# A change to a kernel

A Trainium2 kernel in raw Bass. Each change is traced through the code before it is run; then its result is given, and at the end why.

## The inputs

From the reference program:

~~~python
kernel_name = 'mk_adj_preln_d1_adj_r2_8334d9'
_drawn_inputs = setup_inputs
def setup_inputs(seed: int=0):
    np.random.seed(seed)
    _w = jnp.asarray
    def _rec_inputs():
        import jax
        import jax.numpy as jnp
        _gk = jax.random.key(seed)
        x = -0.0005207 + 1.001 * jax.random.normal(jax.random.fold_in(_gk, 1), (16, 512, 128), jnp.float32)
        _a = jax.random.bernoulli(jax.random.fold_in(_gk, 2), 0.0078125, (16, 512, 512))
        _a = jnp.logical_or(_a, jnp.swapaxes(_a, -1, -2))
        _a = jnp.logical_or(_a, jnp.eye(512, dtype=bool))
        adj = _a.astype(jnp.int32)
        return (x, adj)
    x, adj = _rec_inputs()
    def _L0_gnn_setup():
        import jax, jax.numpy as jnp
        import numpy as np
        BS, N, D, R = (16, 256, 128, 2)
        key = jax.random.key(seed)
        ks = jax.random.split(key, 9)
        s = 1.0 / np.sqrt(D)
        return {'encoded_spans': jax.random.normal(ks[0], (BS, N, D), dtype=jnp.float32), 'w_rel1': jax.random.normal(ks[1], (R, D, D), dtype=jnp.float32) * s, 'w_root1': jax.random.normal(ks[2], (D, D), dtype=jnp.float32) * s, 'b1': jnp.zeros((D,), dtype=jnp.float32), 'w_rel2': jax.random.normal(ks[3], (R, D, D), dtype=jnp.float32) * s, 'w_root2': jax.random.normal(ks[4], (D, D), dtype=jnp.float32) * s, 'b2': jnp.zeros((D,), dtype=jnp.float32), 'aug_adj': jax.random.randint(ks[5], (BS, N, N), 0, 16, dtype=jnp.int64), 'punct_graph': jax.random.randint(ks[6], (BS, N, N), 0, 16, dtype=jnp.int64)}
    _L0_gnn_all = _L0_gnn_setup()
    _L0_gnn_in = {k: v for k, v in _L0_gnn_all.items() if k in ('w_rel1', 'w_root1', 'b1', 'w_rel2', 'w_root2', 'b2')}
    del _L0_gnn_all
    return {'x': x, 'adj': adj, 'L0_gnn_w_rel1': _L0_gnn_in['w_rel1'], 'L0_gnn_w_root1': _L0_gnn_in['w_root1'], 'L0_gnn_b1': _L0_gnn_in['b1'], 'L0_gnn_w_rel2': _L0_gnn_in['w_rel2'], 'L0_gnn_w_root2': _L0_gnn_in['w_root2'], 'L0_gnn_b2': _L0_gnn_in['b2']}
def setup_inputs(seed=0):
    import zlib
    import numpy as np
    out = dict(_drawn_inputs(seed))
    spreads = {'L0_gnn_b1': (0.0, 0.1), 'L0_gnn_b2': (0.0, 0.1)}
    factors = {}
    for name, (base, spread) in spreads.items():
        noise = np.random.default_rng([zlib.crc32(name.encode()), seed]).standard_normal(out[name].shape)
        drawn = base * np.exp(spread * noise) if base else spread * noise
        out[name] = jnp.asarray(drawn.astype(out[name].dtype))
    for name, factor in factors.items():
        out[name] = (out[name] * factor).astype(out[name].dtype)
    return out
~~~

## The kernel

This version passes the check below. Parts that the changes do not touch are left out, as marked.

~~~python
from contextlib import ExitStack
import concourse.bass as bass
from concourse import mybir
F32 = mybir.dt.float32
F32R = mybir.dt.float32r
BF16 = mybir.dt.bfloat16
I32 = mybir.dt.int32
ALU = mybir.AluOpType
ACT = mybir.ActivationFunctionType
P = 128
EPS = 1e-5
def graph_block_kernel(nc, x, adj, w_rel1, w_root1, b1, w_rel2, w_root2, b2, out):
    BATCHES, N, D = x.shape
    K = N // P
    assert D == P and N == K * P and K % 2 == 0
    ADJ, MASKS, TWO = 3, 5, 2
    PROMPT = 2
    WEIGHT_LOADS = 3
    EMPTY_REL, REL, ROOT = 0, 1, 2
    adj_rows = adj.rearrange("b (k p) j -> b p k j", p=P)
    x_rows = x.rearrange("b (k p) d -> b p k d", p=P)
    out_rows = out.rearrange("b (k p) d -> b p k d", p=P)
    rdeg_all = nc.dram_tensor("rdeg_all", [BATCHES, N], F32).ap()
    LAST = BATCHES - 1
    def has(b):
        return 0 <= b < BATCHES
    def columns(half):
        return slice(0, N) if half is None else slice(half * N // 2, (half + 1) * N // 2)
    def blocks(half):
        return slice(0, K) if half is None else slice(half * K // 2, (half + 1) * K // 2)
    def upto(b, half):
        return b + 1 if half is None else b + 1 + half
    with ExitStack() as ctx:
        def sb(name, shape, dt):
            return ctx.enter_context(nc.sbuf_tensor(name, shape, dt))
        def sbs(name, count, shape, dt):
            return [sb(f"{name}{i}", shape, dt) for i in range(count)]
        def psum(name, shape, dt):
            return ctx.enter_context(nc.psum_tensor(name, shape, dt))
        def sem(name):
            return ctx.enter_context(nc.semaphore(name))
        x_all = sb("x_all", [P, BATCHES * K, D], F32)
        adj_in = sbs("adj_in", ADJ, [P, K, N], I32)
        mask = sbs("mask", MASKS, [P, K, N], F32R)
        weights = sb("weights", [P, 2, 3, D], F32)
        weights_hi = sb("weights_hi", [P, 2, 2, D], F32R)
# ... lines 47 to 52 left out
        ones = sb("ones", [P, 1], BF16)
        ident = sb("ident", [P, P], F32)
        minus_half = sb("minus_half", [P, K], F32)
        minus_one = sb("minus_one", [P, K], F32)
        eps = sb("eps", [P, K], F32)
        block_stats = sbs("block_stats", TWO, [P, K, 6], F32)
        mean_var = sbs("mean_var", TWO, [P, K, 2], F32)
        var_eps = sbs("var_eps", TWO, [P, K], F32)
        neg_mean = sbs("neg_mean", TWO, [P, K], F32)
        rstd = sbs("rstd", TWO, [P, K], F32)
        shift = sbs("shift", TWO, [P, K], F32)
        h0 = sbs("h0", TWO, [P, K, D], F32)
        h0_hi = sbs("h0_hi", TWO, [P, K, D], F32R)
        h0_lo = sbs("h0_lo", TWO, [P, K, D], F32R)
        h0T_hi = sbs("h0T_hi", TWO, [P, N], F32R)
        h0T_lo = sbs("h0T_lo", TWO, [P, N], F32R)
        minus_h1_hi = sbs("minus_h1_hi", TWO, [P, K, D], F32R)
        minus_h1_lo = sbs("minus_h1_lo", TWO, [P, K, D], F32R)
        minus_h1T = sbs("minus_h1T", TWO, [P, N], F32)
        minus_h1T_hi = sbs("minus_h1T_hi", TWO, [P, N], F32R)
        minus_h1T_lo = sbs("minus_h1T_lo", TWO, [P, N], F32R)
        minus_h2T = sbs("minus_h2T", TWO, [P, N], F32)
        expT = [sb(f"expT_l{i}", [P, N], F32) for i in range(2)]
        nT = [sbs(f"nT_l{i}_", TWO, [P, N], F32) for i in range(2)]
        nT_hi = [sbs(f"nT_hi_l{i}_", TWO, [P, N], F32R) for i in range(2)]
        nT_lo = [sbs(f"nT_lo_l{i}_", TWO, [P, N], F32R) for i in range(2)]
        deg = sbs("deg", TWO, [P, K], F32)
        rdeg = sbs("rdeg", PROMPT, [P, K], F32)
        rdegT = sbs("rdegT", TWO, [K, P], F32)
        rdeg_row = sbs("rdeg_row", MASKS, [P, N], F32)
        out_sb = sbs("out_sb", TWO, [P, K, D], F32)
        agg_ps = [psum(f"agg_ps_l{i}", [P, N], F32) for i in range(2)]
        v_ps = [psum(f"v_ps_l{i}", [P, N], F32) for i in range(2)]
        h0T_ps = psum("h0T_ps", [P, N], F32)
        minus_h1_ps = psum("minus_h1_ps", [P, K, D], F32)
        minus_h2_ps = psum("minus_h2_ps", [P, K, D], F32)
        deg_ps = psum("deg_ps", [P, N], F32)
        x_loaded = [sem(f"x_loaded{i}") for i in range(BATCHES)]
        adj_loaded = [[sem(f"adj_loaded{i}_{half}") for half in range(2)] for i in range(ADJ)]
        out_stored = [sem(f"out_stored{i}") for i in range(TWO)]
        weights_loaded = [sem(f"weights_loaded_l{i}") for i in range(2)]
        constants_set = sem("constants_set")
        ident_zeroed = sem("ident_zeroed")
        var_eps_done = sem("var_eps_done")
        neg_mean_done = sem("neg_mean_done")
# ... lines 98 to 110 left out
        n_done = [sem(f"n_done_l{i}") for i in range(2)]
        n_hi_done = [sem(f"n_hi_done_l{i}") for i in range(2)]
        n_lo_done = [sem(f"n_lo_done_l{i}") for i in range(2)]
        exp_done = [sem(f"exp_done_l{i}") for i in range(2)]
        clipped_done = [sem(f"clipped_done_l{i}") for i in range(2)]
        h_done = [sem(f"h_done_l{i}") for i in range(2)]
        agg_done = [sem(f"agg_done_l{i}") for i in range(2)]
        linear_done = [sem(f"linear_done_l{i}") for i in range(2)]
        weights_hi_done = sem("weights_hi_done")
        weights_lo_done = sem("weights_lo_done")
        empty_relation_done = sem("empty_relation_done")
        bias_done = sem("bias_done")
        mask_done = sem("mask_done")
        block_stats_done = sem("block_stats_done")
        stats_done = sem("stats_done")
        deg_summed = sem("deg_summed")
        deg_done = sem("deg_done")
        deg_transposed = sem("deg_transposed")
        rdeg_done = sem("rdeg_done")
        rdeg_spread = sem("rdeg_spread")
        rdeg_row_done = sem("rdeg_row_done")
        rdeg_saved = [sem(f"rdeg_saved{i}") for i in range(TWO)]
        rdeg_row_loaded = [sem(f"rdeg_row_loaded{i}") for i in range(MASKS)]
        minus_bias_done = sem("minus_bias_done")
        h0_transposed = sem("h0_transposed")
        h1_transposed = sem("h1_transposed")
        h2_transposed = sem("h2_transposed")
        out_done = sem("out_done")
        def wait(eng, semaphore, count):
            if count > 0:
                eng.wait_ge(semaphore, count)
        def x_block(b, k):
            return x_all[:, b * K + k, :]
        def transfers(b, buffers):
            return len(range(b, PROMPT - 1, -buffers))
        block = ctx.enter_context(nc.Block())
        @block.sync
        def _(sp):
            def load_x(b):
                sp.dma_start(x_all[:, b * K:(b + 1) * K, :], x_rows[b]).then_inc(x_loaded[b], 16)
            def load_adj(b, half):
                wait(sp, mask_done, 2 * (b - ADJ + 1))
                sp.dma_start(adj_in[b % ADJ][:, blocks(half), :], adj_rows[b][:, blocks(half), :]
                             ).then_inc(adj_loaded[b % ADJ][half], 16)
            def load_weights(layer):
                rel, root, b = ((w_rel1, w_root1, b1), (w_rel2, w_root2, b2))[layer]
                sp.dma_start(weights[:, layer, EMPTY_REL:REL + 1, :], rel.rearrange("r d e -> d r e")
                             ).then_inc(weights_loaded[layer], 16)
                sp.dma_start(weights[:, layer, ROOT, :], root).then_inc(weights_loaded[layer], 16)
                sp.dma_start(bias_in[:, layer:layer + 1], b.rearrange("(p a) -> p a", a=1)
                             ).then_inc(weights_loaded[layer], 16)
            def store(b, half=None):
                sp.wait_ge(out_done, upto(b, half))
                sp.dma_start(out_rows[b][:, blocks(half), :], out_sb[b % TWO][:, blocks(half), :]
                             ).then_inc(out_stored[b % TWO], 16)
            def save_rdeg(b):
                sp.wait_ge(rdeg_done, b + 1)
                sp.dma_start(rdeg_all[b].rearrange("(c q) -> c q", q=P), rdegT[b % TWO][:]
                             ).then_inc(rdeg_saved[b % TWO], 16)
            def spread_rdeg(b):
                sp.wait_ge(rdeg_saved[b % TWO], 16 * transfers(b, TWO))
                wait(sp, n_done[1], b - MASKS + 1)
                sp.dma_start(rdeg_row[b % MASKS][:], rdeg_all[b:b + 1, :].to_broadcast([P, N])
                             ).then_inc(rdeg_row_loaded[b % MASKS], 16)
            def step(s):
                load_adj(s, 1)
                save_rdeg(s - 1)
                load_adj(s + 2, 0)
                load_x(s + 3)
                spread_rdeg(s - 1)
                store(s - 6)
            load_x(0)
            load_adj(0, 0)
            load_adj(0, 1)
# ... lines 185 to 254 left out
            for i in range(TWO):
                sp.wait_ge(out_stored[i], 16 * (BATCHES // TWO + (i == LAST % TWO)))
        @block.tensor
        def _(pe):
            def multiply_empty_relation(layer):
                pe.wait_ge(weights_loaded[layer], 16 * WEIGHT_LOADS)
                pe.wait_ge(constants_set, 1)
                wait(pe, bias_done, layer)
                nc.tensor.matmul(v_ps[1][:, layer:layer + 1], weights[:, layer, EMPTY_REL, :], zeros[:],
                                 start=True, stop=True).then_inc(empty_relation_done, 1)
            def raise_clock():
                pe.wait_ge(constants_set, 1)
                for i in range(28):
                    nc.tensor.transpose(deg_ps[:, i % K * P:(i % K + 1) * P], ident[:], ident[:])
            def aggregate_first_hi(half):
                if half == 0:
                    pe.wait_ge(h0_hi_half_done, 1)
                    pe.wait_ge(mask_done, 1)
                else:
                    pe.wait_ge(h0_hi_done, 1)
                    pe.wait_ge(mask_done, 2)
                for k in range(half * K // 2, (half + 1) * K // 2):
                    nc.tensor.matmul(agg_ps[0][:], h0_hi[0][:, k, :], mask[0][:, k, :], start=(k == 0), stop=False)
            def aggregate_hi(layer, b, h_hi, h_hi_done, half=None):
                bank = agg_ps[0] if half == 1 else agg_ps[layer]
                if half == 1:
                    pe.wait_ge(n_done[0], b + 1)
                else:
                    wait(pe, n_done[layer], b)
                pe.wait_ge(h_hi_done, b + 1)
                pe.wait_ge(mask_done, 2 * (b + 1))
                c = columns(half)
                for k in range(K):
                    nc.tensor.matmul(bank[:, c], h_hi[b % TWO][:, k, :], mask[b % MASKS][:, k, c],
                                     start=(k == 0), stop=False)
            def aggregate_lo(layer, b, h_lo, h_lo_done, half=None):
                bank = agg_ps[0] if half == 1 else agg_ps[layer]
                pe.wait_ge(h_lo_done, b + 1)
                c = columns(half)
                for k in range(K):
                    mm = nc.tensor.matmul(bank[:, c], h_lo[b % TWO][:, k, :], mask[b % MASKS][:, k, c],
                                          start=False, stop=(k == K - 1))
                mm.then_inc(agg_done[layer], 1)
            def root_hi(layer, b, hT_hi, hT_hi_done, half=None):
                if b == 0:
                    pe.wait_ge(weights_lo_done, layer + 1)
                    if layer == 1:
                        pe.wait_ge(bias_done, 2)
                bank = v_ps[0] if half == 1 else v_ps[layer]
                if half == 1:
                    pe.wait_ge(h_done[0], b + 1)
                else:
                    wait(pe, h_done[layer], b)
                pe.wait_ge(hT_hi_done, b + 1)
                c = columns(half)
                for w in (weights_hi, weights_lo):
                    nc.tensor.matmul(bank[:, c], w[:, layer, ROOT - REL, :], hT_hi[b % TWO][:, c],
                                     start=(w is weights_hi), stop=False)
            def root_lo(layer, b, hT_lo, hT_lo_done, half=None):
                bank = v_ps[0] if half == 1 else v_ps[layer]
                pe.wait_ge(hT_lo_done, b + 1)
                c = columns(half)
                nc.tensor.matmul(bank[:, c], weights_hi[:, layer, ROOT - REL, :], hT_lo[b % TWO][:, c],
                                 start=False, stop=False)
            def rel_hi(layer, b, half=None):
                bank = v_ps[0] if half == 1 else v_ps[layer]
                pe.wait_ge(n_hi_done[layer], upto(b, half))
                c = columns(half)
                for w in (weights_hi, weights_lo):
                    nc.tensor.matmul(bank[:, c], w[:, layer, 0, :], nT_hi[layer][b % TWO][:, c],
                                     start=False, stop=False)
            def rel_lo(layer, b, half=None):
                bank = v_ps[0] if half == 1 else v_ps[layer]
                pe.wait_ge(n_lo_done[layer], upto(b, half))
                c = columns(half)
                nc.tensor.matmul(bank[:, c], weights_hi[:, layer, 0, :], nT_lo[layer][b % TWO][:, c],
                                 start=False, stop=True).then_inc(linear_done[layer], 1)
            def sum_degrees(b):
                pe.wait_ge(mask_done, 2 * (b + 1))
                pe.wait_ge(constants_set, 1)
                wait(pe, rdeg_done, b)
                wait(pe, rdeg_row_done, min(b, PROMPT))
                halves = mask[b % MASKS][:].bitcast(BF16).rearrange("p k (j t) -> p k j t", t=2)
                for c in range(K):
                    for k in range(K):
                        mm = nc.tensor.matmul(deg_ps[:, c:c + 1], halves[:, k, c * P:(c + 1) * P, 1], ones[:],
                                              start=(k == 0), stop=(k == K - 1))
                mm.then_inc(deg_summed, 1)
            def transpose_degree(b):
                pe.wait_ge(deg_done, b + 1)
                nc.tensor.transpose(deg_ps[0:K, P:2 * P], deg[b % TWO][:], ident[:]).then_inc(deg_transposed, 1)
            def spread_first_rdeg(b):
                pe.wait_ge(rdeg_done, b + 1)
                for c in range(K):
                    mm = nc.tensor.transpose(deg_ps[:, c * P:(c + 1) * P],
                                             rdeg[b][:, c:c + 1].to_broadcast([P, P]), ident[:])
                mm.then_inc(rdeg_spread, 1)
            def transpose_h0(b):
                pe.wait_ge(constants_set, 1)
                pe.wait_ge(h0_done, b + 1)
                wait(pe, h0T_lo_done, b)
                for k in range(K):
                    mm = nc.tensor.transpose(h0T_ps[:, k * P:(k + 1) * P], h0[b % TWO][:, k, :], ident[:])
                mm.then_inc(h0_transposed, 1)
            def transpose_h1(b):
                pe.wait_ge(h_done[0], b + 1)
                wait(pe, h1_lo_done, b)
                for k in range(K):
                    mm = nc.tensor.transpose(minus_h1_ps[:, k, :], minus_h1T[b % TWO][:, k * P:(k + 1) * P], ident[:])
                mm.then_inc(h1_transposed, 1)
            def transpose_h2(b, half=None):
                bank = minus_h1_ps if half == 1 else minus_h2_ps
                pe.wait_ge(h_done[1], upto(b, half))
                if half == 1:
                    pe.wait_ge(h1_lo_done, b + 1)
                else:
                    wait(pe, out_done, b)
                for k in range(K)[blocks(half)]:
                    mm = nc.tensor.transpose(bank[:, k, :], minus_h2T[b % TWO][:, k * P:(k + 1) * P], ident[:])
                mm.then_inc(h2_transposed, 1)
            def step(s):
                sum_degrees(s)
                transpose_h0(s)
                aggregate_lo(0, s - 1, h0_lo, h0_lo_done)
                root_hi(1, s - 3, minus_h1T_hi, h1T_hi_done)
                transpose_degree(s)
                transpose_h2(s - 4)
                transpose_h1(s - 2)
                root_lo(1, s - 3, minus_h1T_lo, h1T_lo_done)
                root_hi(0, s - 1, h0T_hi, h0T_hi_done)
                rel_hi(1, s - 3)
                aggregate_hi(1, s - 2, minus_h1_hi, h1_hi_done)
                rel_lo(1, s - 3)
                rel_hi(0, s - 1)
                root_lo(0, s - 1, h0T_lo, h0T_lo_done)
                aggregate_lo(1, s - 2, minus_h1_lo, h1_lo_done)
                rel_lo(0, s - 1)
                aggregate_hi(0, s, h0_hi, h0_hi_done)
            raise_clock()
            sum_degrees(0)
            transpose_h0(0)
            aggregate_first_hi(0)
            spread_first_rdeg(0)
            aggregate_first_hi(1)
            multiply_empty_relation(0)
            aggregate_lo(0, 0, h0_lo, h0_lo_done)
            sum_degrees(1)
            root_hi(0, 0, h0T_hi, h0T_hi_done)
            transpose_h0(1)
            spread_first_rdeg(1)
            root_lo(0, 0, h0T_lo, h0T_lo_done)
            aggregate_hi(0, 1, h0_hi, h0_hi_done)
            multiply_empty_relation(1)
            sum_degrees(2)
            rel_hi(0, 0)
            aggregate_lo(0, 1, h0_lo, h0_lo_done)
            transpose_degree(2)
            rel_lo(0, 0)
            transpose_h0(2)
            aggregate_hi(0, 2, h0_hi, h0_hi_done)
            aggregate_lo(0, 2, h0_lo, h0_lo_done)
            root_hi(0, 1, h0T_hi, h0T_hi_done)
            transpose_h1(0)
            root_lo(0, 1, h0T_lo, h0T_lo_done)
            rel_hi(0, 1)
            aggregate_hi(1, 0, minus_h1_hi, h1_hi_done)
            rel_lo(0, 1)
            aggregate_lo(1, 0, minus_h1_lo, h1_lo_done)
            root_hi(1, 0, minus_h1T_hi, h1T_hi_done)
            sum_degrees(3)
            transpose_h0(3)
            transpose_degree(3)
            root_lo(1, 0, minus_h1T_lo, h1T_lo_done)
            rel_hi(1, 0)
            transpose_h1(1)
            root_hi(0, 2, h0T_hi, h0T_hi_done)
            rel_lo(1, 0)
            root_lo(0, 2, h0T_lo, h0T_lo_done)
            aggregate_hi(1, 1, minus_h1_hi, h1_hi_done)
            rel_hi(0, 2)
            aggregate_lo(1, 1, minus_h1_lo, h1_lo_done)
            rel_lo(0, 2)
            aggregate_hi(0, 3, h0_hi, h0_hi_done)
            for s in range(4, 14):
                step(s)
            sum_degrees(14)
            aggregate_lo(0, 13, h0_lo, h0_lo_done)
            root_hi(1, 11, minus_h1T_hi, h1T_hi_done)
            transpose_h2(10)
            transpose_degree(14)
            transpose_h1(12)
            transpose_h0(14)
            root_lo(1, 11, minus_h1T_lo, h1T_lo_done)
            root_hi(0, 13, h0T_hi, h0T_hi_done)
            rel_hi(1, 11)
            aggregate_hi(1, 12, minus_h1_hi, h1_hi_done)
            rel_lo(1, 11)
            rel_hi(0, 13)
            root_lo(0, 13, h0T_lo, h0T_lo_done)
            aggregate_lo(1, 12, minus_h1_lo, h1_lo_done)
            rel_lo(0, 13)
            sum_degrees(15)
            aggregate_hi(0, 14, h0_hi, h0_hi_done)
            root_hi(1, 12, minus_h1T_hi, h1T_hi_done)
            aggregate_lo(0, 14, h0_lo, h0_lo_done)
            transpose_degree(15)
            transpose_h0(15)
            transpose_h2(11)
            root_lo(1, 12, minus_h1T_lo, h1T_lo_done)
            rel_hi(1, 12)
            root_hi(0, 14, h0T_hi, h0T_hi_done)
            transpose_h1(13)
            rel_lo(1, 12)
            root_lo(0, 14, h0T_lo, h0T_lo_done)
            rel_hi(0, 14)
            aggregate_hi(1, 13, minus_h1_hi, h1_hi_done)
            rel_lo(0, 14)
            aggregate_lo(1, 13, minus_h1_lo, h1_lo_done)
            transpose_h2(12)
            aggregate_hi(0, 15, h0_hi, h0_hi_done)
            root_hi(1, 13, minus_h1T_hi, h1T_hi_done)
            aggregate_lo(0, 15, h0_lo, h0_lo_done)
            root_hi(0, 15, h0T_hi, h0T_hi_done)
# ... lines 478 to 508 left out
        def _(act):
            def round_h1(b):
                act.wait_ge(h1_transposed, b + 1)
                wait(act, agg_done[1], b - 1)
                nc.scalar.activation(minus_h1_hi[b % TWO][:], minus_h1_ps[:], ACT.Copy).then_inc(h1_hi_done, 1)
            def copy_first_rdeg(b):
                act.wait_ge(rdeg_spread, b + 1)
                nc.scalar.activation(rdeg_row[b][:], deg_ps[:], ACT.Copy).then_inc(rdeg_row_done, 1)
            def normalise_first(half):
                act.wait_ge(rstd_done, 1)
                for k in range(half * K // 2, (half + 1) * K // 2):
                    a = nc.scalar.activation(h0[0][:, k, :], x_block(0, k), ACT.Relu,
                                             bias=shift[0][:, k:k + 1], scale=rstd[0][:, k:k + 1])
                a.then_inc((h0_half_done, h0_done)[half], 1)
            def round_first_h0(half):
                act.wait_ge((h0_half_done, h0_done)[half], 1)
                nc.scalar.activation(h0_hi[0][:, blocks(half), :], h0[0][:, blocks(half), :], ACT.Copy
                                     ).then_inc((h0_hi_half_done, h0_hi_done)[half], 1)
            def normalise(b):
                act.wait_ge(rstd_done, b + 1)
                wait(act, h0_transposed, b - 1)
                wait(act, h0_lo_done, b - 1)
                for k in range(K):
                    a = nc.scalar.activation(h0[b % TWO][:, k, :], x_block(b, k), ACT.Relu,
                                             bias=shift[b % TWO][:, k:k + 1], scale=rstd[b % TWO][:, k:k + 1])
                a.then_inc(h0_done, 1)
            def round_h0(b):
                act.wait_ge(h0_done, b + 1)
                wait(act, agg_done[0], b - 1)
                nc.scalar.activation(h0_hi[b % TWO][:], h0[b % TWO][:], ACT.Copy).then_inc(h0_hi_done, 1)
            def round_h0T(b):
                act.wait_ge(h0_transposed, b + 1)
                wait(act, linear_done[0], b - 1)
                nc.scalar.activation(h0T_hi[b % TWO][:], h0T_ps[:], ACT.Copy).then_inc(h0T_hi_done, 1)
            def round_h1T(b):
                act.wait_ge(h_done[0], b + 1)
                wait(act, linear_done[1], b - 1)
                nc.scalar.activation(minus_h1T_hi[b % TWO][:], minus_h1T[b % TWO][:], ACT.Copy).then_inc(h1T_hi_done, 1)
            def round_n(layer, b, half=None):
                act.wait_ge(n_done[layer], upto(b, half))
                wait(act, linear_done[layer], b - 1)
                c = columns(half)
                nc.scalar.activation(nT_hi[layer][b % TWO][:, c], nT[layer][b % TWO][:, c], ACT.Copy
                                     ).then_inc(n_hi_done[layer], 1)
            def exp(layer, b, half=None):
                if b == 0:
                    act.wait_ge(bias_done, layer + 1)
                act.wait_ge(linear_done[layer], upto(b, half))
                c = columns(half)
                wait(act, h_done[layer], b)
                nc.scalar.activation(expT[layer][:, c], (v_ps[0] if half == 1 else v_ps[layer])[:, c], ACT.Exp, bias=bias[:, layer:layer + 1],
                                     scale=(1.0, -1.0)[layer]).then_inc(exp_done[layer], 1)
            def clip_exp(layer, b, half=None):
                act.wait_ge(exp_done[layer], upto(b, half))
                c = columns(half)
                nc.scalar.activation(expT[layer][:, c], expT[layer][:, c], ACT.Relu, bias=1.0, scale=-1.0
                                     ).then_inc(clipped_done[layer], 1)
            def round_weights(layer):
                act.wait_ge(weights_loaded[layer], 16 * WEIGHT_LOADS)
                nc.scalar.activation(weights_hi[:, layer, :, :], weights[:, layer, REL:ROOT + 1, :], ACT.Copy
                                     ).then_inc(weights_hi_done, 1)
            act.wait_ge(constants_set, 1)
            nc.scalar.activation(exp_of_zero[:], zeros[:], ACT.Exp)
            def step(s):
                round_h0T(s)
                round_n(1, s - 3)
                round_h0(s)
                round_h1(s - 2)
                round_n(0, s - 1)
                round_h1T(s - 2)
                normalise(s + 1)
                exp(1, s - 3)
                clip_exp(1, s - 3)
                exp(0, s - 1)
                clip_exp(0, s - 1)
# ... lines 584 to 670 left out
            clip_exp(1, LAST, 1)
        @block.vector
        def _(dve):
            def add_bias(layer):
                dve.wait_ge(empty_relation_done, layer + 1)
                nc.vector.tensor_tensor(bias[:, layer:layer + 1], v_ps[1][:, layer:layer + 1],
                                        bias_in[:, layer:layer + 1], ALU.add).then_inc(bias_done, 1)
                if layer == 0:
                    dve.wait_ge(bias_done, 1)
                    nc.vector.tensor_scalar(minus_bias[:], bias[:, 0:1], -1.0, None, ALU.mult).then_inc(minus_bias_done, 1)
            def rest_h1(b):
                dve.wait_ge(h1_hi_done, b + 1)
                wait(dve, agg_done[1], b - 1)
                nc.vector.tensor_tensor(minus_h1_lo[b % TWO][:], minus_h1_ps[:], minus_h1_hi[b % TWO][:].bitcast(F32), ALU.subtract
                                        ).then_inc(h1_lo_done, 1)
            def divide_by_degree(layer, b, half=None):
                dve.wait_ge(agg_done[layer], upto(b, half))
                if b < PROMPT:
                    dve.wait_ge(rdeg_row_done, b + 1)
                else:
                    dve.wait_ge(rdeg_row_loaded[b % MASKS], 16 * transfers(b, MASKS))
                wait(dve, n_lo_done[layer], b - 1)
                c = columns(half)
                nc.vector.tensor_tensor(nT[layer][b % TWO][:, c], (agg_ps[0] if half == 1 else agg_ps[layer])[:, c],
                                        rdeg_row[b % MASKS][:, c], ALU.mult).then_inc(n_done[layer], 1)
            def rest_last_n(half):
                dve.wait_ge(n_hi_done[1], upto(LAST, half))
                wait(dve, linear_done[1], LAST - 1)
                c = columns(half)
                nc.vector.tensor_tensor(nT_lo[1][LAST % TWO][:, c], nT[1][LAST % TWO][:, c],
                                        nT_hi[1][LAST % TWO][:, c].bitcast(F32), ALU.subtract).then_inc(n_lo_done[1], 1)
            def rest_h0T(b):
                dve.wait_ge(h0T_hi_done, b + 1)
                wait(dve, linear_done[0], b - 1)
                nc.vector.tensor_tensor(h0T_lo[b % TWO][:], h0T_ps[:], h0T_hi[b % TWO][:].bitcast(F32), ALU.subtract
                                        ).then_inc(h0T_lo_done, 1)
            def make_mask(b, half):
                dve.wait_ge(adj_loaded[b % ADJ][half], 16 * (b // ADJ + 1))
                wait(dve, agg_done[1], b - MASKS + 1)
                nc.vector.tensor_scalar(mask[b % MASKS][:, blocks(half), :], adj_in[b % ADJ][:, blocks(half), :],
                                        1.0, None, ALU.is_equal).then_inc(mask_done, 1)
            def statistics(b):
                dve.wait_ge(x_loaded[b], 16)
                wait(dve, stats_done, b - 1)
                for k in range(K):
                    bn = nc.vector.bn_stats(block_stats[b % TWO][:, k, :], x_block(b, k))
                bn.then_inc(block_stats_done, 1)
            def mean_and_variance(b):
                dve.wait_ge(block_stats_done, b + 1)
                wait(dve, rstd_done, b - 1)
                for k in range(K):
                    bn = nc.vector.bn_aggr(mean_var[b % TWO][:, k, :], block_stats[b % TWO][:, k, :])
                bn.then_inc(stats_done, 1)
            def minus_elu(layer, b, minus_hT, half=None):
                if b == 0 and layer == 0:
                    dve.wait_ge(minus_bias_done, 1)
                dve.wait_ge(clipped_done[layer], upto(b, half))
                c = columns(half)
                if layer == 0:
                    wait(dve, h1_transposed, b - 1)
                    wait(dve, h1T_lo_done, b - 1)
                else:
                    wait(dve, h2_transposed, b - 1)
                nc.vector.scalar_tensor_tensor(minus_hT[b % TWO][:, c], (v_ps[0] if half == 1 else v_ps[layer])[:, c],
                                               minus_bias[:] if layer == 0 else bias[:, 1:2], expT[layer][:, c],
                                               ALU.subtract, ALU.min, reverse0=(layer == 0)).then_inc(h_done[layer], 1)
            def clamp_degree(b):
                dve.wait_ge(deg_summed, b + 1)
                wait(dve, deg_transposed, b - TWO - PROMPT + 1)
                nc.vector.tensor_scalar(deg[b % TWO][:], deg_ps[:, 0:K], 1.0, None, ALU.max).then_inc(deg_done, 1)
            def invert_degree(b):
                if b < PROMPT:
                    dve.wait_ge(deg_done, b + 1)
                    nc.vector.reciprocal(rdeg[b][:], deg[b % TWO][:]).then_inc(rdeg_done, 1)
                else:
                    dve.wait_ge(deg_transposed, b - PROMPT + 1)
                    wait(dve, rdeg_saved[b % TWO], 16 * transfers(b - TWO, TWO))
                    nc.vector.reciprocal(rdegT[b % TWO][:], deg_ps[0:K, P:2 * P]).then_inc(rdeg_done, 1)
            def add_x(b, half=None):
                bank = minus_h1_ps if half == 1 else minus_h2_ps
                dve.wait_ge(h2_transposed, upto(b, half))
                wait(dve, out_stored[b % TWO], 16 * (b // TWO))
                nc.vector.tensor_tensor(out_sb[b % TWO][:, blocks(half), :],
                                        x_all[:, b * K:(b + 1) * K, :][:, blocks(half), :],
                                        bank[:, blocks(half), :], ALU.subtract).then_inc(out_done, 1)
            def step(s):
                mean_and_variance(s)
                divide_by_degree(1, s - 5)
                minus_elu(1, s - 6, minus_h2T)
                clamp_degree(s - 2)
                minus_elu(0, s - 4, minus_h1T)
                statistics(s + 1)
                invert_degree(s - 2)
                divide_by_degree(0, s - 3)
                make_mask(s - 1, 0)
                rest_h1(s - 4)
                add_x(s - 6)
                rest_h0T(s - 2)
                make_mask(s - 1, 1)
            statistics(0)
            mean_and_variance(0)
            make_mask(0, 0)
            make_mask(0, 1)
            statistics(1)
            clamp_degree(0)
            mean_and_variance(1)
            invert_degree(0)
            rest_h0T(0)
            make_mask(1, 0)
            make_mask(1, 1)
            statistics(2)
            clamp_degree(1)
            invert_degree(1)
            mean_and_variance(2)
            divide_by_degree(0, 0)
            add_bias(0)
            make_mask(2, 0)
            make_mask(2, 1)
            clamp_degree(2)
            rest_h0T(1)
            statistics(3)
            divide_by_degree(0, 1)
            mean_and_variance(3)
            invert_degree(2)
            add_bias(1)
            statistics(4)
            minus_elu(0, 0, minus_h1T)
            rest_h0T(2)
            mean_and_variance(4)
            statistics(5)
            rest_h1(0)
            make_mask(3, 0)
            make_mask(3, 1)
            mean_and_variance(5)
            divide_by_degree(1, 0)
            clamp_degree(3)
            minus_elu(0, 1, minus_h1T)
            statistics(6)
            invert_degree(3)
            divide_by_degree(0, 2)
            make_mask(4, 0)
            rest_h1(1)
            rest_h0T(3)
            make_mask(4, 1)
            mean_and_variance(6)
            divide_by_degree(1, 1)
            minus_elu(1, 0, minus_h2T)
            clamp_degree(4)
            minus_elu(0, 2, minus_h1T)
            statistics(7)
            add_x(0)
            invert_degree(4)
            divide_by_degree(0, 3)
            make_mask(5, 0)
            rest_h1(2)
            rest_h0T(4)
            make_mask(5, 1)
            for s in range(7, 14):
                step(s)
            divide_by_degree(1, 9)
            statistics(15)
            minus_elu(1, 8, minus_h2T)
            clamp_degree(12)
            minus_elu(0, 10, minus_h1T)
            invert_degree(12)
            mean_and_variance(14)
            divide_by_degree(0, 11)
            mean_and_variance(15)
            make_mask(13, 0)
            rest_h1(10)
            add_x(8)
            rest_h0T(12)
            make_mask(13, 1)
            divide_by_degree(1, 10)
            make_mask(14, 0)
            minus_elu(1, 9, minus_h2T)
            clamp_degree(13)
            minus_elu(0, 11, minus_h1T)
            invert_degree(13)
            make_mask(14, 1)
            divide_by_degree(0, 12)
            rest_h1(11)
            add_x(9)
            rest_h0T(13)
            make_mask(15, 0)
            divide_by_degree(1, 11)
            minus_elu(1, 10, minus_h2T)
            minus_elu(0, 12, minus_h1T)
            clamp_degree(14)
            make_mask(15, 1)
            divide_by_degree(0, 13)
            invert_degree(14)
            rest_h1(12)
            add_x(10)
            divide_by_degree(1, 12)
            minus_elu(1, 11, minus_h2T)
            rest_h0T(14)
            clamp_degree(15)
            invert_degree(15)
            minus_elu(0, 13, minus_h1T)
            divide_by_degree(0, 14)
            add_x(11)
            rest_h1(13)
            minus_elu(1, 12, minus_h2T)
            rest_h0T(15)
            add_x(12)
            divide_by_degree(1, 13)
            minus_elu(0, 14, minus_h1T)
            divide_by_degree(0, 15)
            rest_h1(14)
            minus_elu(1, 13, minus_h2T)
            divide_by_degree(1, 14)
            minus_elu(0, 15, minus_h1T)
            add_x(13)
            rest_h1(15)
            minus_elu(1, 14, minus_h2T)
            divide_by_degree(1, LAST, 0)
# ... lines 888 to 896 left out
        def _(pool):
# ... lines 898 to 901 left out
            nc.gpsimd.memset(zeros[:], 0.0)
            nc.gpsimd.memset(ident[:], 0.0).then_inc(ident_zeroed, 1)
            pool.wait_ge(ident_zeroed, 1)
            nc.gpsimd.affine_select(out=ident[:], in_=ident[:], compare_op=ALU.not_equal, fill=1.0, base=0,
                                    pattern=[[-1, P]], channel_multiplier=1).then_inc(constants_set, 1)
            def inverse_deviation(b):
# ... lines 908 to 920 left out
            def rest_h0(b):
                pool.wait_ge(h0_hi_done, b + 1)
                wait(pool, agg_done[0], b - 1)
                nc.gpsimd.tensor_tensor(h0_lo[b % TWO][:], h0[b % TWO][:], h0_hi[b % TWO][:].bitcast(F32),
                                        ALU.subtract).then_inc(h0_lo_done, 1)
            def rest_h1T(b):
                pool.wait_ge(h1T_hi_done, b + 1)
                wait(pool, linear_done[1], b - 1)
                nc.gpsimd.tensor_tensor(minus_h1T_lo[b % TWO][:], minus_h1T[b % TWO][:], minus_h1T_hi[b % TWO][:].bitcast(F32),
                                        ALU.subtract).then_inc(h1T_lo_done, 1)
            def rest_n(layer, b):
                pool.wait_ge(n_hi_done[layer], b + 1)
                wait(pool, linear_done[layer], b - 1)
                nc.gpsimd.tensor_tensor(nT_lo[layer][b % TWO][:], nT[layer][b % TWO][:],
                                        nT_hi[layer][b % TWO][:].bitcast(F32), ALU.subtract
                                        ).then_inc(n_lo_done[layer], 1)
            def rest_weights(layer):
                pool.wait_ge(weights_hi_done, layer + 1)
                nc.gpsimd.tensor_tensor(weights_lo[:, layer, :, :], weights[:, layer, REL:ROOT + 1, :],
                                        weights_hi[:, layer, :, :].bitcast(F32), ALU.subtract
                                        ).then_inc(weights_lo_done, 1)
            def step(s):
                rest_h0(s)
                rest_h1T(s - 2)
                inverse_deviation(s + 2)
                rest_n(1, s - 2)
                rest_n(0, s)
# ... lines 948 to 985 left out
_INS = ['x', 'adj', 'L0_gnn_w_rel1', 'L0_gnn_w_root1', 'L0_gnn_b1', 'L0_gnn_w_rel2', 'L0_gnn_w_root2', 'L0_gnn_b2']
def kernel(**inputs):
# ... lines 988 to 993 left out
    for name in _INS:
        a = _np.ascontiguousarray(inputs[name])
        arrays[f"in_{name}_dram"] = a
        args.append(nc.dram_tensor(f"in_{name}_dram", a.shape, _mybir.dt.from_np(a.dtype), kind="ExternalInput").ap())
    out = nc.dram_tensor("out_dram", inputs["x"].shape, _mybir.dt.float32, kind="ExternalOutput").ap()
# ... lines 999 to 1002 left out
~~~

## The check

Each version is built for the chip and then run in the instruction-level simulator with its race detector on. The run must end, and the outputs must be finite and agree with the reference within bounds. A version can fail by a data race, a semaphore race, a deadlock, NaN or inf, wrong values, a read of memory that it has not written, or a refusal by the build. The simulator fills memory that was never written with NaN and refuses most reads of bytes that still belong to an earlier tile.

## Change 1, to the kernel above

~~~diff
--- before.py
+++ after.py
@@ -77,7 +77,7 @@
         nT_hi = [sbs(f"nT_hi_l{i}_", TWO, [P, N], F32R) for i in range(2)]
         nT_lo = [sbs(f"nT_lo_l{i}_", TWO, [P, N], F32R) for i in range(2)]
         deg = sbs("deg", TWO, [P, K], F32)
-        rdeg = sbs("rdeg", PROMPT, [P, K], F32)
+        rdeg = sbs("rdeg", TWO, [P, K], F32)
         rdegT = sbs("rdegT", TWO, [K, P], F32)
         rdeg_row = sbs("rdeg_row", MASKS, [P, N], F32)
         out_sb = sbs("out_sb", TWO, [P, K, D], F32)
@@ -125,8 +125,9 @@
         stats_done = sem("stats_done")
         deg_summed = sem("deg_summed")
         deg_done = sem("deg_done")
-        deg_transposed = sem("deg_transposed")
+        rdeg_transposed = sem("rdeg_transposed")
         rdeg_done = sem("rdeg_done")
+        rdegT_done = sem("rdegT_done")
         rdeg_spread = sem("rdeg_spread")
         rdeg_row_done = sem("rdeg_row_done")
         rdeg_saved = [sem(f"rdeg_saved{i}") for i in range(TWO)]
@@ -164,7 +165,7 @@
                 sp.dma_start(out_rows[b][:, blocks(half), :], out_sb[b % TWO][:, blocks(half), :]
                              ).then_inc(out_stored[b % TWO], 16)
             def save_rdeg(b):
-                sp.wait_ge(rdeg_done, b + 1)
+                sp.wait_ge(rdegT_done, b - PROMPT + 1)
                 sp.dma_start(rdeg_all[b].rearrange("(c q) -> c q", q=P), rdegT[b % TWO][:]
                              ).then_inc(rdeg_saved[b % TWO], 16)
             def spread_rdeg(b):
@@ -332,22 +333,22 @@
             def sum_degrees(b):
                 pe.wait_ge(mask_done, 2 * (b + 1))
                 pe.wait_ge(constants_set, 1)
-                wait(pe, rdeg_done, b)
                 wait(pe, rdeg_row_done, min(b, PROMPT))
+                wait(pe, rdegT_done, b - PROMPT)
                 halves = mask[b % MASKS][:].bitcast(BF16).rearrange("p k (j t) -> p k j t", t=2)
                 for c in range(K):
                     for k in range(K):
                         mm = nc.tensor.matmul(deg_ps[:, c:c + 1], halves[:, k, c * P:(c + 1) * P, 1], ones[:],
                                               start=(k == 0), stop=(k == K - 1))
                 mm.then_inc(deg_summed, 1)
-            def transpose_degree(b):
-                pe.wait_ge(deg_done, b + 1)
-                nc.tensor.transpose(deg_ps[0:K, P:2 * P], deg[b % TWO][:], ident[:]).then_inc(deg_transposed, 1)
+            def transpose_rdeg(b):
+                pe.wait_ge(rdeg_done, b + 1)
+                nc.tensor.transpose(deg_ps[0:K, P:2 * P], rdeg[b % TWO][:], ident[:]).then_inc(rdeg_transposed, 1)
             def spread_first_rdeg(b):
                 pe.wait_ge(rdeg_done, b + 1)
                 for c in range(K):
                     mm = nc.tensor.transpose(deg_ps[:, c * P:(c + 1) * P],
-                                             rdeg[b][:, c:c + 1].to_broadcast([P, P]), ident[:])
+                                             rdeg[b % TWO][:, c:c + 1].to_broadcast([P, P]), ident[:])
                 mm.then_inc(rdeg_spread, 1)
             def transpose_h0(b):
                 pe.wait_ge(constants_set, 1)
@@ -377,7 +378,7 @@
                 transpose_h0(s)
                 aggregate_lo(0, s - 1, h0_lo, h0_lo_done)
                 root_hi(1, s - 3, minus_h1T_hi, h1T_hi_done)
-                transpose_degree(s)
+                transpose_rdeg(s)
                 transpose_h2(s - 4)
                 transpose_h1(s - 2)
                 root_lo(1, s - 3, minus_h1T_lo, h1T_lo_done)
@@ -408,7 +409,7 @@
             sum_degrees(2)
             rel_hi(0, 0)
             aggregate_lo(0, 1, h0_lo, h0_lo_done)
-            transpose_degree(2)
+            transpose_rdeg(2)
             rel_lo(0, 0)
             transpose_h0(2)
             aggregate_hi(0, 2, h0_hi, h0_hi_done)
@@ -423,7 +424,7 @@
             root_hi(1, 0, minus_h1T_hi, h1T_hi_done)
             sum_degrees(3)
             transpose_h0(3)
-            transpose_degree(3)
+            transpose_rdeg(3)
             root_lo(1, 0, minus_h1T_lo, h1T_lo_done)
             rel_hi(1, 0)
             transpose_h1(1)
@@ -441,7 +442,7 @@
             aggregate_lo(0, 13, h0_lo, h0_lo_done)
             root_hi(1, 11, minus_h1T_hi, h1T_hi_done)
             transpose_h2(10)
-            transpose_degree(14)
+            transpose_rdeg(14)
             transpose_h1(12)
             transpose_h0(14)
             root_lo(1, 11, minus_h1T_lo, h1T_lo_done)
@@ -457,7 +458,7 @@
             aggregate_hi(0, 14, h0_hi, h0_hi_done)
             root_hi(1, 12, minus_h1T_hi, h1T_hi_done)
             aggregate_lo(0, 14, h0_lo, h0_lo_done)
-            transpose_degree(15)
+            transpose_rdeg(15)
             transpose_h0(15)
             transpose_h2(11)
             root_lo(1, 12, minus_h1T_lo, h1T_lo_done)
@@ -736,16 +737,17 @@
                                                ALU.subtract, ALU.min, reverse0=(layer == 0)).then_inc(h_done[layer], 1)
             def clamp_degree(b):
                 dve.wait_ge(deg_summed, b + 1)
-                wait(dve, deg_transposed, b - TWO - PROMPT + 1)
+                wait(dve, rdeg_done, b - TWO + 1)
                 nc.vector.tensor_scalar(deg[b % TWO][:], deg_ps[:, 0:K], 1.0, None, ALU.max).then_inc(deg_done, 1)
             def invert_degree(b):
-                if b < PROMPT:
-                    dve.wait_ge(deg_done, b + 1)
-                    nc.vector.reciprocal(rdeg[b][:], deg[b % TWO][:]).then_inc(rdeg_done, 1)
-                else:
-                    dve.wait_ge(deg_transposed, b - PROMPT + 1)
-                    wait(dve, rdeg_saved[b % TWO], 16 * transfers(b - TWO, TWO))
-                    nc.vector.reciprocal(rdegT[b % TWO][:], deg_ps[0:K, P:2 * P]).then_inc(rdeg_done, 1)
+                dve.wait_ge(deg_done, b + 1)
+                wait(dve, rdeg_spread, min(b - TWO + 1, PROMPT))
+                wait(dve, rdeg_transposed, b - TWO - PROMPT + 1)
+                nc.vector.reciprocal(rdeg[b % TWO][:], deg[b % TWO][:]).then_inc(rdeg_done, 1)
+            def copy_rdegT(b):
+                dve.wait_ge(rdeg_transposed, b - PROMPT + 1)
+                wait(dve, rdeg_saved[b % TWO], 16 * transfers(b - TWO, TWO))
+                nc.vector.tensor_copy(rdegT[b % TWO][:], deg_ps[0:K, P:2 * P]).then_inc(rdegT_done, 1)
             def add_x(b, half=None):
                 bank = minus_h1_ps if half == 1 else minus_h2_ps
                 dve.wait_ge(h2_transposed, upto(b, half))
@@ -787,11 +789,12 @@
             make_mask(2, 0)
             make_mask(2, 1)
             clamp_degree(2)
+            invert_degree(2)
             rest_h0T(1)
             statistics(3)
             divide_by_degree(0, 1)
             mean_and_variance(3)
-            invert_degree(2)
+            copy_rdegT(2)
             add_bias(1)
             statistics(4)
             minus_elu(0, 0, minus_h1T)
@@ -804,9 +807,10 @@
             mean_and_variance(5)
             divide_by_degree(1, 0)
             clamp_degree(3)
+            invert_degree(3)
             minus_elu(0, 1, minus_h1T)
             statistics(6)
-            invert_degree(3)
+            copy_rdegT(3)
             divide_by_degree(0, 2)
             make_mask(4, 0)
             rest_h1(1)
@@ -816,10 +820,11 @@
             divide_by_degree(1, 1)
             minus_elu(1, 0, minus_h2T)
             clamp_degree(4)
+            invert_degree(4)
             minus_elu(0, 2, minus_h1T)
             statistics(7)
             add_x(0)
-            invert_degree(4)
+            copy_rdegT(4)
             divide_by_degree(0, 3)
             make_mask(5, 0)
             rest_h1(2)
@@ -831,8 +836,9 @@
             statistics(15)
             minus_elu(1, 8, minus_h2T)
             clamp_degree(12)
+            invert_degree(12)
             minus_elu(0, 10, minus_h1T)
-            invert_degree(12)
+            copy_rdegT(12)
             mean_and_variance(14)
             divide_by_degree(0, 11)
             mean_and_variance(15)
@@ -845,8 +851,9 @@
             make_mask(14, 0)
             minus_elu(1, 9, minus_h2T)
             clamp_degree(13)
+            invert_degree(13)
             minus_elu(0, 11, minus_h1T)
-            invert_degree(13)
+            copy_rdegT(13)
             make_mask(14, 1)
             divide_by_degree(0, 12)
             rest_h1(11)
@@ -857,9 +864,10 @@
             minus_elu(1, 10, minus_h2T)
             minus_elu(0, 12, minus_h1T)
             clamp_degree(14)
+            invert_degree(14)
             make_mask(15, 1)
             divide_by_degree(0, 13)
-            invert_degree(14)
+            copy_rdegT(14)
             rest_h1(12)
             add_x(10)
             divide_by_degree(1, 12)
@@ -867,6 +875,7 @@
             rest_h0T(14)
             clamp_degree(15)
             invert_degree(15)
+            copy_rdegT(15)
             minus_elu(0, 13, minus_h1T)
             divide_by_degree(0, 14)
             add_x(11)
~~~

### Trace

1. The diff, hunk by hunk.
   - `rdeg`: `PROMPT` to `TWO` buffers; both are 2.
   - Semaphores: `deg_transposed` becomes `rdeg_transposed`; `rdegT_done` is new.
   - `save_rdeg`: waits for `rdegT_done` at b-1 in place of `rdeg_done` at b+1.
   - `sum_degrees`: drops `rdeg_done >= b`, gains `rdegT_done >= b - 2`. `transpose_degree` becomes `transpose_rdeg`, reading `rdeg[b % TWO]` into `deg_ps[0:K, P:2 * P]`. `spread_first_rdeg` indexes `rdeg[b % TWO]`.
   - Tensor `step` and four straight-line hunks: renamed call for 2, 3, 14, 15 and the loop.
   - `clamp_degree`: waits for `rdeg_done >= b-1`. `invert_degree` now only writes `rdeg`; the new `copy_rdegT` moves `deg_ps` to `rdegT`.
   - Vector straight-line hunks: `invert_degree` moved up and `copy_rdegT` added for b = 2, 3, 4, 12, 13, 14, 15.

2. Space and operands. With `PROMPT = TWO = 2`, `rdeg` keeps its shape [128, 4], so nothing grows. `transpose_rdeg` takes an fp32 SBUF [128, 4] input with `ident` and writes [4, 128] fp32 in PSUM, as the former transpose did with `deg`. `copy_rdegT` is a VectorE copy from PSUM to SBUF, a pairing the Trainium skill allows. These operands are legal.

3. First batches: does dropping `wait(pe, rdeg_done, b)` expose `deg_ps`? `sum_degrees(1)` waits for `rdeg_row_done >= 1`. That comes from `copy_first_rdeg(0)`, which waited for `rdeg_spread >= 1`; the spread waited for `rdeg_done >= 1`, `invert_degree(0)` for `deg_done >= 1`, and that is the completion of `clamp_degree(0)`. So the clamp's read and ScalarE's read both end first. `sum_degrees(2)` waits for `rdeg_row_done >= 2`, the same chain for batch 1. `wait(pe, rdegT_done, 0)` emits nothing. The chain closes it.

4. `sum_degrees(3)` waits for `rdegT_done >= 1`, the copy for batch 2. That copy waits for `rdeg_transposed >= 1`, which follows `rdeg_done >= 3`, `deg_done >= 3` and the clamp's read. So every VectorE read of the bank for batch 2 ends before TensorE writes it for batch 3. Between clamp 2 and copy 2, `transpose_rdeg(2)` writes after `rdeg_done >= 3` and the copy reads after its completion. No bank conflict arises.

5. Buffer reuse of `deg` and `rdeg`. `clamp_degree(2)` overwrites `deg[0]`, read by `invert_degree(0)`; its wait is `rdeg_done >= 1`, which is exactly that reader. `invert_degree(2)` overwrites `rdeg[0]`, read by `spread_first_rdeg(0)`; its wait is `rdeg_spread >= min(1, 2) = 1`. `invert_degree(3)` asks for 2. `invert_degree(4)` overwrites `rdeg[0]`, read by `transpose_rdeg(2)`; its wait is `rdeg_transposed >= 4-2-2+1 = 1`. `invert_degree(5)` asks for 2, which batch 3 gives. All are matched.

6. `rdegT` reuse. `copy_rdegT(4)` overwrites `rdegT[0]`; `transfers(2, 2) = len(range(2, 1, -2)) = 1`, so it waits for 16 on `rdeg_saved[0]`, the save of batch 2. `save_rdeg(2)` waits for `rdegT_done >= 1`, the copy for batch 2. The early part of the sync queue is left out, but the count pairing is sound.

7. Do the moved calls stall in the prologue? VectorE issues `clamp_degree(2)`, `invert_degree(2)`, later `copy_rdegT(2)`. TensorE reaches `transpose_rdeg(2)` after `rel_hi(0, 0)` and `aggregate_lo(0, 1, ...)`; `rel_hi(0, 0)` needs `divide_by_degree(0, 0)`, issued earlier on VectorE, and `multiply_empty_relation(1)` needs `add_bias(0)`, also earlier. So no cycle appears there. Batches 3 and 4 likewise have clamp, invert and copy printed in that order.

8. The middle trips. Does the vector `step` call the new copy? The hunk at old line 736 runs 17 lines and ends inside `add_x`; the next starts at old line 787, among the straight-line calls. The vector `step` lies between and is unchanged: `clamp_degree(s - 2)`, `minus_elu(0, s - 4, minus_h1T)`, `statistics(s + 1)`, `invert_degree(s - 2)`, and no `copy_rdegT`. The loop is `for s in range(7, 14)`, covering batches 5 to 11. `invert_degree` formerly wrote `rdegT` for those batches; now it writes only `rdeg`.

9. Counts of `rdegT_done`. The copies before the loop are for batches 2, 3 and 4, so it reaches 3. The next printed copy on VectorE is `copy_rdegT(12)`, after the loop.
   - TensorE `step(5)`: `sum_degrees(5)` asks for `rdegT_done >= 3`, met. `transpose_rdeg(5)` asks for `rdeg_done >= 6`, given by VectorE `step(7)`, whose `clamp_degree(5)` has `deg_summed = 6`.
   - TensorE `step(6)`: its first call, `sum_degrees(6)`, asks for `rdegT_done >= 4`. The value is 3.
   - VectorE `step(8)`: `clamp_degree(6)` asks for `deg_summed >= 7`, which only `sum_degrees(6)` increments.
   
   TensorE waits for a fourth copy; VectorE cannot reach `copy_rdegT(12)` until its queue passes `clamp_degree(6)`. Neither can move.

10. Can a left-out line supply the fourth increment? The vector lines left out follow `divide_by_degree(1, LAST, 0)`, later on the stuck queue. The unprinted lines of the other engines are untouched, and `rdegT_done` is a new name, so they cannot increment it. The sync queue stalls too: `save_rdeg(5)` asks for `rdegT_done >= 4`. Through its own chain, ScalarE and GpSimd then run out of TensorE results.

11. Could another fault appear before it? Through batch 5 the waits of steps 3 to 6 order every changed access: `transpose_rdeg(5)` overwrites the region that `copy_rdegT(4)` reads, but `sum_degrees(5)` ahead of it in order waited for `rdegT_done >= 3`. The values are fine too: reciprocal before the transpose equals reciprocal after it. No earlier race or wrong value is found. The stall does not depend on timing, since 3 is all that can accumulate. The forecast is a deadlock, with TensorE in `sum_degrees(6)` and VectorE in `clamp_degree(6)`.

Verdict before the run: it deadlocks (chance of passing: 2 in 100).

### Result

The version deadlocked.

~~~text
DeadlockException: Deadlock detected!
simulate(): machine quiescent with 37 timeline(s) still parked — deadlock:
  core 0 I-106: parked on SemWait { wait: SyncWait { sync_type: semaphore, id: 170, ant_name: Some("rdegT_done"), wait_mode: sem_ge_imm, wait_value: Some(4), wait_reg: None }, receive_overhead_ns: 0 }
  core 0 I-1863: parked on SemWait { wait: SyncWait { sync_type: semaphore, id: 181, ant_name: Some("h0_transposed"), wait_mode: sem_ge_imm, wait_value: Some(7), wait_reg: None }, receive_overhead_ns: 4 }
  core 0 I-2525: parked on SemWait { wait: SyncWait { sync_type: semaphore, id: 166, ant_name: Some("deg_summed"), wait_mode: sem_ge_imm, wait_value: Some(7), wait_reg: None }, receive_overhead_ns: 11 }
  core 0 I-3180: parked on SemWait { wait: SyncWait { sync_type: semaphore, id: 146, ant_name: Some("n_hi_done_l1"), wait_mode: sem_ge_imm, wait_value: Some(4), wait_reg: None }, receive_overhead_ns: 8 }
  core 0 I-690: parked on SemWait { wait: SyncWait { sync_type: semaphore, id: 170, ant_name: Some("rdegT_done"), wait_mode: sem_ge_imm, wait_value: Some(4), wait_reg: None }, receive_overhead_ns: 29 }
[cut]
~~~

## Trying a fix

Steps 8 to 10 found this fault: the vector `step` never calls `copy_rdegT`. The cut message shows two parked waits for `rdegT_done` at 4, matching `sum_degrees(6)` and `save_rdeg(5)`, and `deg_summed` at 7, matching `clamp_degree(6)`. Batches 5 to 11 need inversion before the copy.

~~~diff
--- before.py
+++ after.py
@@ -761,7 +761,8 @@
                 minus_elu(1, s - 6, minus_h2T)
                 clamp_degree(s - 2)
+                invert_degree(s - 2)
                 minus_elu(0, s - 4, minus_h1T)
                 statistics(s + 1)
-                invert_degree(s - 2)
+                copy_rdegT(s - 2)
                 divide_by_degree(0, s - 3)
                 make_mask(s - 1, 0)
~~~

The loop adds seven copies to the three before it and the four after it, giving 14, the count that `save_rdeg(15)` needs. The copy stands where the old inversion waited for the transpose, and the inversion directly follows its clamp, so no new cycle appears. The reuse waits cover both buffers. The remaining risk is a race or wait in the later batches or left-out tail that the deadlock hid; it looks small. Chance of passing: 93 in 100.

The patched version passed the check.

The run confirms the cause and the forecast: with copies for batches 5 to 11 the check passes, and no second fault shows, though the version was not run on a chip. The patch cures the fault, adds no wait beyond those inside `copy_rdegT` and gives up no part of the change. The earlier place of `invert_degree(s - 2)` matches most straight-line calls, but no run tested that move apart from the added copy.

## Why change 1 failed

The deciding rule comes from the code: a wait needs an increment that can still be reached. The next copy, `copy_rdegT(12)`, stands behind the loop in the same queue.

Before the change, `invert_degree` wrote `rdegT` and incremented `rdeg_done` itself, so the loop's existing call sufficed.

A chip would hang too: these waits are unsatisfiable, which the Trainium skill (Debugging Trainium Hangs) names as a cause of hangs.

The trace in hindsight. The forecast was right. Steps 8 and 9 decided it.

One detail is false and one is loose. Step 1 says "`invert_degree` moved up and `copy_rdegT` added" for a list that includes 15; for batch 15 only the copy was added, and `invert_degree(15)` stayed in place. Step 8 names the hunk by its old line, 736, but its count of 17 lines is that of the new side; the old side has 16. Neither affects the finding.

Step 6 left the early sync queue open, since it is not printed; the patched version's pass bears out its count pairing. Step 10 treats left-out lines soundly: the diff shows them unchanged, so they cannot use the new name. The run reached the predicted stall, so step 7's prologue did not block.

To carry over. When one call is split into two and the second carries a new semaphore, check every place that issued the old call, the loop's `step` included: where the work of the second call is still needed, it must be issued too. Batches 0 and 1 need no `copy_rdegT`, because the old call did not write `rdegT` for them either. Then compare the increments reachable before each wait with its value.
